# A change to a kernel

A Trainium2 kernel in raw Bass. Each change is traced through the code before it is run; then its result is given, and at the end why.

## The inputs

The reference program's inputs, by name, type and shape:

~~~text
x: float32 [6250, 128]
src: int32 [100000]
dst: int32 [100000]
edge_attr_128: float32 [100000, 128]
edge_attr_16: float32 [100000, 16]
edge_weight: float32 [100000]
L0_gnn_Wm1: float32 [306, 128]
L0_gnn_bm1: float32 [128]
L0_gnn_Wm2: float32 [128, 128]
L0_gnn_bm2: float32 [128]
L0_gnn_Wm3: float32 [128, 128]
L0_gnn_bm3: float32 [128]
L0_gnn_Wu1: float32 [256, 128]
L0_gnn_bu1: float32 [128]
L0_gnn_Wu2: float32 [128, 128]
L0_gnn_bu2: float32 [128]
L0_gnn_Wi1: float32 [128, 128]
L0_gnn_bi1: float32 [128]
L0_gnn_Wi2: float32 [128, 128]
L0_gnn_bi2: float32 [128]
L1_gnn_att_w: float32 [1, 384]
L1_gnn_att_b: float32 [1]
~~~

## The kernel

This version passes the check below. Parts that the changes do not touch are left out, as marked.

~~~python
N, E, H = 6250, 100000, 128
P = 128
NB = 49
NP = NB * P
ME = 512
M = 196
LASTB = E - ME
MASKED = (M * ME - E) // 4
TR = 6400
K = 4
RAD = 50
GRP = 4
W = 128
TOP = NP - W
NE, NGP, NOD, NST = 5, 3, 6, 5
FORCE = None
def edge0(m):
    return min(m * ME, LASTB)
class Plan:
    SEMS = {}
    def __init__(self, nc, ctx, prefix):
        self.nc, self.ctx, self.prefix = nc, ctx, prefix
        self.queues = {k: [] for k in ("pe", "act", "dve", "pool", "sp")}
        self.counts, self.owner = {}, {}
    def op(self, eng, fn, *waits, inc=None, n=1):
        if inc is not None:
            if inc not in self.counts:
                self.SEMS[self.prefix + inc] = self.ctx.enter_context(self.nc.semaphore(self.prefix + inc))
                self.counts[inc], self.owner[inc] = 0, eng
            assert self.owner[inc] == eng, inc
            self.counts[inc] += n
        self.queues[eng].append((fn, [w for w in waits if w is not None], inc, n))
        return self.at(inc) if inc is not None else None
    def at(self, inc):
        return (self.prefix + inc, self.counts[inc]) if inc in self.counts else None
    def run(self, eng, e, seen):
        for fn, waits, inc, n in self.queues[eng]:
            for name, value in waits:
                if seen.get(name, 0) < value:
                    e.wait_ge(self.SEMS[name], value)
                    seen[name] = value
            ins = fn()
            if inc is not None:
                ins.then_inc(self.SEMS[self.prefix + inc], n)
def gnn_kernel(nc, A, out):
# ... lines 46 to 49 left out
    ALU, ACT, AX = mybir.AluOpType, mybir.ActivationFunctionType, mybir.AxisListType
    V, S, T, G, SP = nc.vector, nc.scalar, nc.tensor, nc.gpsimd, nc.sync
    COEFF = -0.5 / (10.0 / 49.0) ** 2
    ctx = ExitStack()
    with ctx:
        pc = Plan(nc, ctx, "c_")
        op = pc.op
        def sb(name, shape, dt=f32):
            return ctx.enter_context(nc.sbuf_tensor(name, shape, dt))
        def dr(name, shape, dt=f32):
            return nc.dram_tensor(name, shape, dt, kind="Internal").ap()
        class Region:
            def __init__(self, name, size):
                self.t, self.size, self.off = sb(name, [P, size]), size, 0
            def take(self, shape, dt=f32):
                n = 1
                for k in shape:
                    n *= k
                words = n if dt != bf16 else n // 2
                assert self.off + words <= self.size
                v = self.t[:, self.off:self.off + words]
                self.off += words
                if dt != f32:
                    v = v.bitcast(dt)
                if len(shape) == 2:
                    v = v.rearrange("p (a b) -> p a b", a=shape[0])
                if len(shape) == 3:
                    v = v.rearrange("p (a b c) -> p a b c", a=shape[0], b=shape[1])
                return v
        banks = [ctx.enter_context(nc.psum_tensor(f"bank{i}", [P, 512], f32)) for i in range(8)]
# ... lines 80 to 85 left out
        thr, wcol, dummy, noff = (cst[:, 256 + i:257 + i] for i in range(4))
# ... lines 87 to 92 left out
        mds = sb("mds", [P, 4, M])
# ... lines 94 to 109 left out
        attw = sb("attw", [P, 3, H])
# ... lines 111 to 118 left out
        ring = Region("ring", 17000)
        zerof = ring.t[:, 17000 - H:17000]
# ... lines 121 to 123 left out
        tabs = {k: [dr(f"tab_{k}{i}", [TR, H]) for i in range(K)] for k in ("s", "h", "d")}
# ... lines 125 to 134 left out
        assert ra.off <= 2 * NP
        stg = [ring.take([2, 2, 3 * H], bf16) for _ in range(NST)]
        stf = [ring.take([2, 256]) for _ in range(NST)]
        ring.off = 0
        def load(dst, src, eng="sp", name="ld"):
            e = {"sp": SP, "act": S}[eng]
            return op(eng, lambda: e.dma_start(dst, src), inc=f"{name}_{eng}", n=16)
        z0 = op("dve", lambda: V.memset(zerof, 0.0), inc="z0")
        zr = op("dve", lambda: V.memset(rows[64:128, :, 1, :], 0), inc="zr")
        for t, v in ((wc[0][:, :], 0.0), (wc[1][:, :], 0.0), (bias3[:, :, :], 0.0), (bm2r[:, :, :], 0.0), (zerob[:, :], 0.0),
                     (onesb[:, :], 1.0), (ones1, 1.0), (bt[:, :, :], 0.0)):
            z1 = op("dve", lambda t=t, v=v: V.memset(t, v), inc="z0")
        for j, nm in enumerate(("bm1", "bm2", "bu1", "bi2")):
            load(brow[0:1, j, :], A["L0_gnn_" + nm].rearrange("(o f) -> o f", o=1), name="brow")
        load(cst[:, :], A["consts"], "act", "cst")
        for u, name in enumerate(("src", "dst")):
            a = A[name]
            for r, (e0, n, p0, j) in enumerate(((0, P, 0, 0), (P * ME, 67, 0, 1), (LASTB, 1, 67, 1))):
                op("sp", lambda a=a, u=u, e0=e0, n=n, p0=p0, j=j: SP.dma_start(
                    rows[p0:p0 + n, u, j, :], a[e0:e0 + n * ME].rearrange("(m e) -> m e", e=ME)), zr, inc="ri" + name, n=16)
        full = NB - 1
        zx = op("dve", lambda: V.memset(x_sb[96:128, full, :], 0.0), inc="z0")
        for b0 in range(0, full, 12):
            op("act", lambda b0=b0: S.dma_start(x_sb[:, b0:b0 + 12, :],
                                                A["x"][b0 * P:(b0 + 12) * P, :].rearrange("(b p) f -> p b f", p=P)),
               inc="lx", n=16)
        op("act", lambda: S.dma_start(x_sb[0:N - full * P, full, :], A["x"][full * P:N, :]), zx, inc="lx", n=16)
        load(wm1a[:, :, :], A["L0_gnn_Wm1"][0:256, :].rearrange("(a p) f -> p a f", p=P))
        load(wm3, A["L0_gnn_Wm3"])
        load(wu1[:, :, :], A["L0_gnn_Wu1"].rearrange("(a p) f -> p a f", p=P))
        load(wu2, A["L0_gnn_Wu2"])
        load(wi1, A["L0_gnn_Wi1"])
        for j, nm in enumerate(("bm3", "bu2", "bi1")):
            load(bcol[:, j:j + 1], A["L0_gnn_" + nm].rearrange("(p o) -> p o", o=1))
        load(wm2[:, :], A["L0_gnn_Wm2"])
        load(wi2[:, :], A["L0_gnn_Wi2"])
        load(attw[:, :, :].rearrange("p a f -> p (a f)"), A["L1_gnn_att_w"].to_broadcast([P, 3 * H]))
        load(attb[:, :], A["L1_gnn_att_b"].rearrange("(o f) -> o f", o=1).to_broadcast([P, 1]))
        for i in range(2):
            op("sp", lambda i=i: SP.dma_start(wc[i][64 * i:64 * i + RAD, :], A["L0_gnn_Wm1"][256:256 + RAD, :]), z1,
               inc="ld_sp", n=16)
        wld, cld = pc.at("ld_sp"), pc.at("cst_act")
        def zero_tables(pl, k):
            for i in range(K):
                for j in range(5):
                    v = tabs[k][i].rearrange("(p r) c -> p (r c)", p=P)[:, j * 1280:(j + 1) * 1280]
                    z = pl.op("sp", lambda v=v: SP.dma_start(
                        v.rearrange("p (a f) -> p a f", f=H),
                        zerof.rearrange("p (o f) -> p o f", o=1).to_broadcast([P, 10, H])), z0, inc="tz", n=16)
            return z
        op("dve", lambda: V.tensor_copy(identb[:, :], ident), cld, inc="c0")
        c0 = op("dve", lambda: V.tensor_copy(iotab[:, :], iota), inc="c0")
        cur, t = brow.rearrange("o a f -> o (a f)"), None
        for k in range(3):
            c1 = op("dve", lambda k=k, cur=cur: V.tensor_copy(bpart[0:1, k, :], cur), t, pc.at("brow_sp"), inc="c1")
            if k < 2:
                nxt = bres[0:1, k, :]
                t = op("dve", lambda k=k, cur=cur, nxt=nxt: V.tensor_tensor(nxt, cur, bpart[0:1, k, :], ALU.subtract), c1,
                       inc="c1")
                cur = nxt
        for k in range(3):
            b3 = op("sp", lambda k=k: SP.dma_start(bias3[k:k + 1, :, :].rearrange("o a f -> o (a f)"), bpart[0:1, k, :]),
                    c1, z1, inc="b3", n=16)
        tcp = {}
        nt = 0
        for u, (k, name) in enumerate((("s", "src"), ("d", "dst"))):
            ri = pc.at("ri" + name)
            r = rows[:, u]
            op("dve", lambda r=r: V.tensor_single_scalar(rlo, r, 127, ALU.bitwise_and), ri, tcp.get("cv"), inc="r0")
            d0 = op("dve", lambda r=r: V.tensor_single_scalar(rhi, r, 7, ALU.logical_shift_right), inc="r0")
            op("dve", lambda: V.tensor_copy(rlf, rlo), d0, tcp.get("pe"), inc="r0")
# ... lines 206 to 217 left out
        cols0 = pc.at("r1")
        w = op("dve", lambda: V.scalar_tensor_tensor(out=mds[:, :, :], in0=hi["s"][:, :, :], scalar=128.0,
                                                     in1=lo["s"][:, :, :], op0=ALU.mult, op1=ALU.add), cols0, inc="r2")
        w2 = op("dve", lambda: V.scalar_tensor_tensor(out=rel[:, :, :], in0=hi["d"][:, :, :], scalar=128.0,
                                                      in1=lo["d"][:, :, :], op0=ALU.mult, op1=ALU.add), inc="r2")
        w = op("dve", lambda: V.tensor_copy(gis[:, :, :], mds[:, :, :]), w, inc="r2")
        w = op("dve", lambda: V.tensor_scalar(mds[:, :, :], mds[:, :, :], dummy, None, ALU.subtract), w, inc="r2")
        op("dve", lambda: V.memset(mds[0:MASKED, :, M - 1], 0.0), w, inc="r2")
        for t in (lo["s"], hi["s"], lo["d"], hi["d"]):
            cols = op("dve", lambda t=t: V.memset(t[0:MASKED, :, M - 1], -1.0), w2, inc="r2")
        op("dve", lambda: V.tensor_reduce(mn, rows[:, 1], AX.X, ALU.min), pc.at("ridst"), inc="r3")
        d = op("dve", lambda: V.tensor_reduce(mx, rows[:, 1], AX.X, ALU.max), inc="r3")
        d = op("dve", lambda: V.tensor_scalar(bs, mn, float(TOP), None, ALU.min), d, inc="r3")
        op("dve", lambda: V.tensor_copy(bsr, bs.rearrange("p (a o) -> p a o", o=1).to_broadcast([P, 2, P])), d, inc="r3")
        d = op("dve", lambda: V.tensor_tensor(mx, mx, bs, ALU.subtract), d, inc="r3")
        d = op("dve", lambda: V.tensor_scalar(mx, mx, float(W - 1), None, ALU.is_gt), d, inc="r3")
        for j, n in ((0, P), (1, M - P)):
            op("pe", lambda j=j, n=n: T.matmul(banks[5][:, j * P:j * P + n], bsr[:, j, :], ident[:, 0:n], start=(j == 0),
# ... lines 236 to 270 left out
        def table_sums(q):
            nq = min(2, NB - 2 * q)
            bk = banks[3 + q % 2]
            for i in range(nq):
                b = 2 * q + i
                op("pe", lambda b=b, i=i: T.matmul(bk[:, i * 256:(i + 1) * 256], xT[:, b * P:(b + 1) * P], wm1a[:, :, :],
                                                   start=(i == 0), stop=False, skip_group_check=True),
                   fr["x", b // 4], fr.get(("f", q - 2)), wld, inc="pq")
                t = op("pe", lambda i=i: T.matmul(bk[:, i * 256 + 128:i * 256 + 256], onesb[:, :], bias3[:, 0, :],
                                                  start=False, stop=True, skip_group_check=True), b3, inc="pq")
            fr["t", q] = t
        def table_first(q):
            nq = min(2, NB - 2 * q)
            sg, src = stg[q % NST], banks[3 + q % 2][:, 0:256 * nq].rearrange("p (i a f) -> p i a f", i=nq, a=2)
            sfv = stf[q % NST][:, 0:nq, :].rearrange("p i (a f) -> p i a f", a=2)
            sgv = sg[:, 0:nq].rearrange("p i a (k f) -> p i a k f", k=3)
            a1 = op("act", lambda: S.copy(sgv[:, :, :, 0, :], src), fr["t", q], pc.at(f"pt{q % NST}"), inc="p1")
            fr["f", q] = op("dve", lambda: V.tensor_tensor(sfv, src, sgv[:, :, :, 0, :], ALU.subtract), a1, inc="p2")
        def table_rest(q):
            nq = min(2, NB - 2 * q)
            sg = stg[q % NST]
            sfv = stf[q % NST][:, 0:nq, :].rearrange("p i (a f) -> p i a f", a=2)
            sgv = sg[:, 0:nq].rearrange("p i a (k f) -> p i a k f", k=3)
            a2 = op("act", lambda: S.copy(sgv[:, :, :, 1, :], sfv), fr["f", q], inc="p1")
            d2 = op("dve", lambda: V.tensor_tensor(sgv[:, :, :, 2, :], sfv, sgv[:, :, :, 1, :], ALU.subtract), a2, inc="p2")
            for j, tb in enumerate((ptab, qtab)):
                op("sp", lambda j=j, tb=tb: SP.dma_start(
                    tb[2 * q * P:(2 * q + nq) * P, :].rearrange("(i p) f -> p i f", p=P), sg[:, 0:nq, j, :]), d2,
                    inc=f"pt{q % NST}", n=16)
# ... lines 300 to 303 left out
        tabdone = [pc.at(f"pt{i}") for i in range(NST)]
# ... lines 305 to 307 left out
        op("pe", lambda: T.matmul(banks[7][:, 0:NB], zerob[:, 0:P], zerob[:, 0:NB], start=True, stop=False,
                                  skip_group_check=True), wready, inc="acc0")
        def tail_norm(pl, state):
            def dv(fn, *w):
                state["dv"] = pl.op("dve", fn, state.get("dv"), *w, inc="nd")
                return state["dv"]
            def ac(fn, *w):
                return pl.op("act", fn, *w, inc="na")
            def rstd(o):
                d = dv(lambda: V.tensor_scalar(o[:, :], mv[:, :, 1], 1e-5, None, ALU.add))
                a = ac(lambda: S.activation(o[:, :], o[:, :], ACT.Sqrt), d)
                return dv(lambda: V.reciprocal(o[:, :], o[:, :]), a)
            return dv, ac, rstd
        def log_scale(dv, ac):
# ... lines 322 to 327 left out
            dv(lambda: V.reciprocal(nb[6][:, :], nb[2][:, :]))
            dv(lambda: V.scalar_tensor_tensor(out=nb[3][:, :], in0=nb[5][:, :], scalar=0.5, in1=nb[6][:, :], op0=ALU.mult,
                                              op1=ALU.mult))
            dv(lambda: V.tensor_tensor(nb[5][:, :], nb[4][:, :], nb[4][:, :], ALU.mult))
            dv(lambda: V.tensor_scalar(nb[6][:, :], nb[5][:, :], 1 / 9, 1 / 7, ALU.mult, ALU.add))
            for c in (1 / 5, 1 / 3, 1.0):
                dv(lambda: V.tensor_tensor(nb[6][:, :], nb[6][:, :], nb[5][:, :], ALU.mult))
                dv(lambda c=c: V.tensor_scalar(nb[6][:, :], nb[6][:, :], c, None, ALU.add))
            dv(lambda: V.tensor_scalar(nb[5][:, :], nb[4][:, :], 0.0625, None, ALU.is_lt))
            dv(lambda: V.tensor_tensor(nb[6][:, :], nb[6][:, :], nb[3][:, :], ALU.subtract))
            dv(lambda: V.tensor_tensor(nb[6][:, :], nb[6][:, :], nb[5][:, :], ALU.mult))
            dv(lambda: V.tensor_tensor(nb[3][:, :], nb[3][:, :], nb[6][:, :], ALU.add))
            for j in range(2):
                dv(lambda j=j: V.tensor_tensor(ab[j][:, :], ab[j][:, :], nb[3][:, :], ALU.mult))
                for k in range(3):
                    dv(lambda j=j, k=k: V.tensor_copy(abp[:, j, k, :], ab[j][:, :]))
                    if k < 2:
                        dv(lambda j=j, k=k: V.tensor_tensor(ab[j][:, :], ab[j][:, :], abp[:, j, k, :], ALU.subtract))
        def image_scale(dv, ac):
            d = dv(lambda: V.tensor_scalar(nb[1][:, :], nb[1][:, :], 1e-30, None, ALU.max))
            a = ac(lambda: S.activation(nb[2][:, :], nb[1][:, :], ACT.Sqrt), d)
            a = ac(lambda: S.activation(nb[4][:, :], nb[2][:, :], ACT.Tanh), a)
            dv(lambda: V.reciprocal(nb[5][:, :], nb[2][:, :]), a)
            dv(lambda: V.tensor_tensor(nb[5][:, :], nb[5][:, :], nb[4][:, :], ALU.mult))
            dv(lambda: V.tensor_scalar(nb[4][:, :], nb[4][:, :], 1e-15, None, ALU.max))
            dv(lambda: V.reciprocal(nb[4][:, :], nb[4][:, :]))
            dv(lambda: V.tensor_scalar(nb[4][:, :], nb[4][:, :], 0.996, 1.0, ALU.mult, ALU.min))
            dv(lambda: V.tensor_tensor(nb[5][:, :], nb[5][:, :], nb[4][:, :], ALU.mult))
        def radial_load(pl, g, wb, free):
            h = GRP // 2
            for half in range(2):
                for c in range(h):
                    e0 = edge0(g * GRP + half * h + c)
                    t = pl.op("sp", lambda half=half, c=c, e0=e0: SP.dma_start(
                        wb[64 * half:64 * half + 64, c, :],
                        A["edge_weight"][e0:e0 + ME].rearrange("(o e) -> o e", o=1).to_broadcast([64, ME])), free,
                        inc=f"wb{g % 2}", n=16)
            return t
        def radial_square(pl, wb, loaded):
            return pl.op("act", lambda: S.activation(wb, wb, ACT.Square, bias=noff), loaded, inc="rsq")
        def radial(pl, wb, rd, a, free):
            return pl.op("act", lambda: S.activation(rd.rearrange("p c (s e) -> p c e s", s=4),
                                                     wb.rearrange("p c (e s) -> p c e s", s=4), ACT.Exp, scale=COEFF), a, free,
                         inc="rex")
        pf = Plan(nc, ctx, "f_")
        fo = pf.op
        rx.off = rt.off = ra.off = ring.off = 0
        gp = [rx.take([4, 3 * H], bf16) for _ in range(NGP)]
        rad = [rx.take([2, ME]) for _ in range(2)]
        wbc = [rx.take([2, ME]) for _ in range(2)]
        qw = [ring.take([3 * H], bf16) for _ in range(3)]
        ea = [ring.take([4, H]) for _ in range(NE)]
        prod = ring.take([4, H])
        ohd = [ring.take([4, W]) for _ in range(NOD)]
        ohl = [ring.take([4, P], bf16) for _ in range(4)]
        ohh = [ring.take([4, P], bf16) for _ in range(4)]
        ohtd = [ring.take([4, P], bf16) for _ in range(3)]
        ohts = [ring.take([8, P], bf16) for _ in range(2)]
        ohlf = [ring.take([4, P]) for _ in range(2)]
        sel = [ring.take([4, P]) for _ in range(2)]
        idf = ring.take([4])
        idx = [ring.take([4], i32) for _ in range(3)]
        mk = ring.take([4, 52])
        oha = [ring.take([4, NB]) for _ in range(2)]
        lg, at = [ring.take([4]) for _ in range(2)], [ring.take([4]) for _ in range(2)]
        bwin = [ring.take([4], bf16) for _ in range(3)]
        at0 = ring.off
        h1 = [ring.take([ME]) for _ in range(2)]
        val = [ring.take([4, H]) for _ in range(2)]
        ring.off = at0
        nu, nt_, nz, nr = [[ring.take([2, H]) for _ in range(2)] for _ in range(4)]
        assert ring.off == at0 + 2048
        rs = [ring.take([4, H]) for _ in range(3)]
        tch = [ra.t[:, i * 2048:(i + 1) * 2048].rearrange("p (k b f) -> p k b f", k=K, b=4) for i in range(3)]
        sup = xT.rearrange("p (b f) -> p b f", b=NB)
        TN = M + 6
        N5 = TN + 29
        PLAIN = N5 + 17 + 3 - M
        items = [("A", m) for m in range(M)] + [("B", m) for m in range(PLAIN)]
        late = 0
        for m in range(PLAIN, M):
            items.append(("BA", m))
            while late * (M - PLAIN) < PLAIN * (m - PLAIN + 1):
                items.append(("T", late))
                late += 1
        k = {}
        free = {}
        tz = zero_tables(pf, "s")
        def base(e, m):
            return e.value_load(baser[0:1, m:m + 1], min_val=0, max_val=TOP)
        z = fo("pool", lambda: G.memset(ra.t[:, :], 0.0), b3, *start, inc="zacc")
        for r in range(4):
            fo("dve", lambda r=r: V.memset(ohh[r], 0.0), *start, *tabdone, inc="zh")
            zh = pf.at("zh")
            k["ohh", r - 4] = fo("dve", lambda r=r: V.memset(ohh[r][:, :, NB:NB + 3], 1.0), zh, inc="zh")
        def prefetch(i):
            if i >= len(items) or items[i][0] == "T":
                return
            m = items[i][1]
            e0, v = edge0(m), ea[i % NE]
            k["ea", i] = fo("sp", lambda: SP.dma_start(
                v, A["edge_attr_128"][e0:e0 + ME, :].rearrange("(p s) f -> p s f", s=4)), *tabdone,
                *k.get(("eafree", i - NE), ()), inc=f"ea{i % NE}", n=16)
        def gather(i):
            if i >= len(items) or items[i][0] != "A":
                return
            m, v, q = items[i][1], gp[i % NGP], qw[i % 3]
            k["qw", i] = fo("sp", lambda: SP.dma_start(q, qtab[bass.ds(base(SP, m), W), :]), *tabdone,
                            k.get(("h1p", i - 3)), inc=f"qw{i % 3}", n=16)
            for s in range(4):
                k["gp", i] = fo("pool", lambda s=s: G.indirect_dma_start(
                    out=v[:, s, :], out_offset=None, in_=ptab[:, :],
                    in_offset=bass.IndirectOffsetOnAxis(ap=gis[:, s, m:m + 1], axis=0)),
                    cols, *tabdone, pc.at("xt"), k.get(("h1p", i - NGP)), inc=f"gp{i % NGP}", n=16)
        def s0(i):
            kind, m = items[i]
            src = "d" if kind == "A" else "s"
            if kind == "A":
                v = ea[i % NE]
                k["dot"] = fo("dve", lambda: V.tensor_tensor(prod, v, attw[:, 2:3, :].to_broadcast([P, 4, H]), ALU.mult),
                              k["ea", i], k.get("ce"), inc="dot")
                k["eafree", i] = [k["dot"]]
            elif kind in ("BA", "T"):
                q = bwin[i % 3]
                k["bw", i] = fo("sp", lambda: SP.dma_start(q, btab[bass.ds(base(SP, m), W), :]), k["btab"],
                                k.get(("gat", i - 3)), inc=f"bw{i % 3}", n=16)
            o, l, h = ohd[i % NOD], ohl[i % 4], ohh[i % 4]
            for s in range(4):
                fo("dve", lambda s=s: V.tensor_scalar(l[:, s, :], iotab[:, :], lo[src][:, s, m:m + 1], None, ALU.is_equal),
                   *k.get(("olfree", i - 4), ()), inc="ol")
            k["oh", i] = fo("dve", lambda: V.tensor_tensor(
                h[:, :, 0:NB], iota[:, 0:NB].rearrange("p (o b) -> p o b", o=1).to_broadcast([P, 4, NB]),
                hi[src][:, :, m:m + 1].to_broadcast([P, 4, NB]), ALU.is_equal), k.get(("ohh", i - 4)),
                *k.get(("ohhfree", i - 4), ()), inc="ol")
            for s in range(4):
                k["od", i] = fo("dve", lambda s=s: V.tensor_scalar(o[:, s, :], iota, rel[:, s, m:m + 1], None, ALU.is_equal),
                                k.get(("odfree", i - NOD)), *start, inc="od")
            if kind == "A":
                k["ce"] = fo("dve", lambda: V.tensor_reduce(ce[:, :, m], prod, AX.X, ALU.add), k["dot"], inc="ce")
        def s1(i):
            kind, m = items[i]
            o, l, h = ohd[i % NOD], ohl[i % 4], ohh[i % 4]
            if kind != "A":
                bk = banks[1][:, :].bitcast(bf16).rearrange("p (a e) -> p a e", a=8)
                n = 4 if kind == "T" else 8
                for s in range(n):
                    w = l[:, s, :] if s < 4 else h[:, s - 4, :]
                    p = fo("pe", lambda s=s, w=w: T.transpose(bk[:, s, :], w, identb[:, :]), k["oh", i], free.get(1), inc="ots")
                ot = ohts[i % 2]
                free[1] = k["ots", i] = fo("act", lambda: S.copy(ot[:, 0:n, :], bk[:, 0:n, :]), p, k.get(("otsfree", i - 2)),
                                           inc="otsc")
            if kind != "B":
# ... lines 480 to 483 left out
                od = ohtd[i % 3]
                free[3] = k["otd", i] = fo("act", lambda: S.copy(od.rearrange("p s e -> p (s e)"), banks[3][:, :]), p2,
                                           k.get(("otdfree", i - 3)), inc="otdc")
            if kind != "T":
                bank, c0_ = (banks[7], 0) if kind == "A" else (banks[0], 0)
                for s in range(4):
                    p = fo("pe", lambda s=s: T.matmul(bank[:, c0_:c0_ + NB], l[:, s, :], h[:, s, 0:NB], start=False, stop=False,
                                                      skip_group_check=True), k["oh", i], inc="cnt")
            k["olfree", i] = [p]
            k["ohhfree", i] = [p]
        def s3c(i):
            if items[i][0] in ("BA", "T"):
                f, l = ohlf[i % 2], ohl[i % 4]
                k["olf", i] = fo("act", lambda: S.copy(f, l), k["oh", i], k.get(("smm", i - 2)), inc="olf")
                k["olfree", i] = k["olfree", i] + [k["olf", i]]
        def s2(i):
# ... lines 500 to 522 left out
            if kind != "T":
# ... lines 524 to 531 left out
                free[2] = k["sel", i] = fo("act", lambda: S.activation(sl.rearrange("p s e -> p (s e)"), banks[2][:, :],
                                                                       ACT.Relu, bias=neg4[:, :]), p, k.get(("rp", i - 2)),
                                           neg4z, inc="sel")
            if kind != "B":
                bw = bwin[i % 3]
                for s in range(4):
                    for u in range(3):
                        fo("pe", lambda s=s, u=u: T.matmul(banks[7][:, s * 52:s * 52 + NB], ot[:, s, :], abp[:, 0, u, :],
                                                           start=(s == 0 and u == 0), stop=(u == 2), skip_group_check=True),
                           k["ots", i], k["abp"], free.get(7), inc="gat")
                for s in range(4):
                    p = fo("pe", lambda s=s: T.matmul(banks[7][:, s * 52 + NB:s * 52 + 52], od[:, s, :], bw[:, 0:3],
                                                      start=False, stop=True, skip_group_check=True), k["otd", i], k["bw", i],
                           inc="gat")
                k["otsfree", i] = k["otdfree", i] = k["gat", i] = p
                lgi = lg[i % 2]
                free[7] = d = fo("dve", lambda: V.tensor_tensor(mk, banks[7][:, 0:208].rearrange("p (s b) -> p s b", s=4),
                                                                h[:, :, 0:52], ALU.mult), p, k.get("mkr"), inc="mk")
                k["mkr"] = d = fo("dve", lambda: V.tensor_reduce(lgi, mk, AX.X, ALU.add), d, k.get(("at", i - 2)), inc="mk")
                k["lg", i] = fo("dve", lambda: V.tensor_tensor(lgi, lgi, ce[:, :, m], ALU.add), d, inc="mk")
        def s2b(i):
            if items[i][0] not in ("BA", "T"):
                return
            lgi, ati, oi, h = lg[i % 2], at[i % 2], oha[i % 2], ohh[i % 4]
            k["at", i] = fo("act", lambda: S.activation(ati, lgi, ACT.Sigmoid, bias=attb[:, :]), k["lg", i],
                            k.get(("oha", i - 2)), inc="at")
            k["oha", i] = fo("dve", lambda: V.tensor_tensor(
                oi, h[:, :, 0:NB], ati.rearrange("p (s o) -> p s o", o=1).to_broadcast([P, 4, NB]), ALU.mult), k["at", i],
                k.get(("smm", i - 2)), inc="oha")
            k["ohhfree", i] = k.get(("ohhfree", i), []) + [k["oha", i]]
        def s3(i):
            kind, m = items[i]
            if kind == "A":
                hh, v, bi = h1[i % 2], val[i % 2], (2, 6)[i % 2]
                bk = banks[bi]
                fo("pe", lambda: T.matmul(bk[:, :], onesb[:, :], bm2r[:, :, :].rearrange("p s f -> p (s f)"), start=True,
                                          stop=False, skip_group_check=True), free.get(bi), inc="h2p")
                for s in range(4):
                    p = fo("pe", lambda s=s: T.matmul(bk[:, s * P:(s + 1) * P], hh[:, s * P:(s + 1) * P], wm2[:, :],
                                                      start=False, stop=True, skip_group_check=True), k["h1", i], inc="h2p")
                k["h2p", i] = p
                free[bi] = k["h2", i] = fo("act", lambda: S.activation(v.rearrange("p s f -> p (s f)"), bk[:, :], ACT.Silu),
                                          p, k.get(("w", i - 2)), inc="h2")
                return
            if kind == "T":
                return
            v, o, sl, r, ix = ea[i % NE], ohd[i % NOD], sel[i % 2], rs[state["nsc"] % 3], idx[state["nsc"] % 3]
            j = state["nsc"]
            state["nsc"] += 1
            for s in range(4):
                fo("pe", lambda s=s: T.matmul(banks[4][:, 0:W], v[:, s, :], o[:, s, :], start=(s == 0), stop=(s == 3),
                                              skip_group_check=True), k["ea", i], k["od", i], *free.get(4, ()), inc="rp")
            for s in range(4):
                fo("pe", lambda s=s: T.matmul(banks[4][:, 128 + s:129 + s], sl[:, s, :], wcol, start=False, stop=True,
                                              skip_group_check=True), k["sel", i], inc="rp")
            p1 = pf.at("rp")
            for s in range(4):
                p = fo("pe", lambda s=s: T.matmul(banks[5][:, s * P:(s + 1) * P], sl[:, s, :], v[:, s, :], start=(s == 0),
                                                  stop=True, skip_group_check=True), free.get(5), inc="rp")
            k["rp", i] = k["odfree", i] = p
            k["eafree", i] = [p]
            gone = [k.get(("sc", j - 3, s)) for s in range(4)]
            free[5] = a = fo("act", lambda: S.copy(r.rearrange("p s f -> p (s f)"), banks[5][:, :]), p, *gone, inc="rs")
            k["idf"] = d = fo("dve", lambda: V.scalar_tensor_tensor(out=idf, in0=banks[4][:, 128:132], scalar=thr,
                                                                    in1=mds[:, :, m], op0=ALU.is_lt, op1=ALU.mult), p1,
                              k.get("idx"), inc="idf")
            k["idx"] = x = fo("dve", lambda: V.tensor_scalar(ix, idf, dummy, None, ALU.add), d, *gone, inc="idx")
            def add():
                w = acce[:, bass.ds(base(V, m), W)]
                return V.tensor_tensor(w, w, banks[4][:, 0:W], ALU.add)
            k["acce"] = e = fo("dve", add, p1, z, k.get("acce"), inc="acce")
            free[4] = [d, e]
            for s in range(4):
                tb = tabs["s"][s]
                k["sc", j, s] = fo("pool", lambda s=s, tb=tb: G.indirect_dma_start(
                    out=tb[:, :], out_offset=bass.IndirectOffsetOnAxis(ap=ix[:, s:s + 1], axis=0), in_=r[:, s, :],
                    in_offset=None, compute_op=ALU.add), a, x, tz, k.get(("sc", j - 1, s)), inc=f"sc{s}", n=16)
        def s4(i):
            kind, m = items[i]
            if kind != "A":
                return
            v, o = val[i % 2], ohd[i % NOD]
            for s in range(4):
                p = fo("pe", lambda s=s: T.matmul(banks[4][:, 0:W], v[:, s, :], o[:, s, :], start=(s == 0), stop=(s == 3)),
                       k["h2", i], *free.get(4, ()), inc="w")
            k["w", i] = k["wlast"] = k["odfree", i] = p
        def s4b(i):
            m = items[i][1]
            if items[i][0] != "A":
                return
            def add():
                w = acch[:, bass.ds(base(V, m), W)]
                return V.tensor_tensor(w, w, banks[4][:, 0:W], ALU.add)
            k["acch"] = d = fo("dve", add, k["w", i], z, k.get("acch"), inc="acch")
            free[4] = [d]
        def s4s(i):
            if items[i][0] in ("BA", "T"):
                f, oi = ohlf[i % 2], oha[i % 2]
                for s in range(4):
                    k["smm", i] = k["sdone"] = fo("pe", lambda s=s: T.matmul(
                        banks[0][:, 98:147], f[:, s, :], oi[:, s, :], start=False, stop=False, skip_group_check=True),
                        k["olf", i], k["oha", i], inc="smm")
        pairs = [list(range(2 * j, min(2 * j + 2, NB))) for j in range(25)]
        def n0(j):
            bl = pairs[j]
            for u, b in enumerate(bl):
                fo("pe", lambda u=u, b=b: T.matmul(banks[3][:, u * P:(u + 1) * P], xT[:, b * P:(b + 1) * P], wu1[:, 0, :],
                                                   start=(u == 0), stop=False, skip_group_check=True), free.get(3), k["acch"],
                   inc="n0")
                fo("pe", lambda u=u: T.matmul(banks[3][:, u * P:(u + 1) * P], onesb[:, :], bias3[:, 2, :], start=False,
                                              stop=False, skip_group_check=True), inc="n0")
                p = fo("pe", lambda u=u, b=b: T.matmul(banks[3][:, u * P:(u + 1) * P], acch[:, b * P:(b + 1) * P], w31[:, :],
                                                       start=False, stop=True, skip_group_check=True), inc="n0")
            t = nz[j % 2]
            for u, b in enumerate(bl):
                d = fo("dve", lambda u=u, b=b: V.scalar_tensor_tensor(
                    out=t[:, u, :], in0=vbc[:, :], scalar=acc[:, 1, b:b + 1], in1=banks[3][:, u * P:(u + 1) * P], op0=ALU.mult,
                    op1=ALU.add), p, k["cntd"], k.get(("nu", j - 2)), k["wlast"], inc="nz")
            free[3] = d
            o, n = nu[j % 2], len(bl)
            k["nu", j] = fo("act", lambda: S.activation(o[:, 0:n, :], t[:, 0:n, :], ACT.Silu), d, k.get(("n1", j - 2)),
                            inc="nu")
        def n1(j):
            bl, o, t = pairs[j], nu[j % 2], nt_[j % 2]
            for u in range(len(bl)):
                p = fo("pe", lambda u=u: T.transpose(banks[6][:, u * P:(u + 1) * P], o[:, u, :], ident), k["nu", j],
                       free.get(6), inc="n1")
            k["n1", j] = p
            n = len(bl)
            free[6] = k["nt", j] = fo("dve", lambda: V.tensor_copy(t[:, 0:n, :], banks[6][:, 0:n * P].rearrange(
                "p (u f) -> p u f", u=n)), p, k.get(("n2", j - 2)), inc="nt")
        def n2(j):
            n, t, r = len(pairs[j]), nt_[j % 2], nr[j % 2]
            k["n2", j] = p = fo("pe", lambda: T.matmul(banks[7][:, 0:n * P], w21[:, :], t[:, 0:n, :], start=True, stop=True),
                                k["nt", j], free.get(7), inc="n2")
            free[7] = k["nr", j] = fo("act", lambda: S.activation(r[:, 0:n, :], banks[7][:, 0:n * P].rearrange(
                "p (u f) -> p u f", u=n), ACT.Silu, bias=b21[:, :]), p, k.get(("n3", j - 2)), inc="nr")
# ... lines 669 to 686 left out
        def n5(b):
            d = fdv(lambda: V.tensor_scalar(x_sb[:, b, :], x_sb[:, b, :], mv[:, b, 0:1], nb[0][:, b:b + 1], ALU.subtract,
                                            ALU.mult))
            fdv(lambda: V.tensor_tensor_reduce(out=junk, in0=x_sb[:, b, :], in1=x_sb[:, b, :], scale=1.0, scalar=0.0,
                                               op0=ALU.mult, op1=ALU.add, accum_out=nb[1][:, b:b + 1]))
            for j in range(2):
                fdv(lambda j=j: V.tensor_tensor_reduce(out=junk, in0=x_sb[:, b, :], in1=attw[:, j, :], scale=1.0, scalar=0.0,
                                                       op0=ALU.mult, op1=ALU.add, accum_out=ab[j][:, b:b + 1]))
        def nodes(t):
            if t == TN:
                k["cntd"] = fo("dve", lambda: V.tensor_copy(acc[:, 1, :], banks[7][:, 0:NB]), pf.at("cnt"), inc="cntd")
                free[7] = k["cntd"]
                for b0 in range(0, full, 12):
                    fo("sp", lambda b0=b0: SP.dma_start(x_sb[:, b0:b0 + 12, :], A["x"][b0 * P:(b0 + 12) * P, :].rearrange(
                        "(b p) f -> p b f", p=P)), k["h1p", M - 1], k["rad", M // GRP - 1], inc="x", n=16)
                zz = fo("dve", lambda: V.memset(x_sb[96:128, full, :], 0.0), k["h1p", M - 1], k["rad", M // GRP - 1],
                        inc="cntd")
                k["x"] = fo("sp", lambda: SP.dma_start(x_sb[0:N - full * P, full, :], A["x"][full * P:N, :]), zz, inc="x",
                            n=16)
            for c, f in ((3, n3), (2, n2), (1, n1), (0, n0)):
                if 0 <= t - TN - c < 25:
                    f(t - TN - c)
            if t == N5 - 1:
                frstd(nb[0])
            if N5 <= t < N5 + 17:
                for b in range(3 * (t - N5), min(3 * (t - N5) + 3, NB)):
                    n5(b)
            if t == N5 + 17:
                log_scale(fdv, fac)
                d = k["abp"] = fdv(lambda: V.tensor_copy(bt[:, :, 0:3], abp[:, 1, :, :].rearrange("p k b -> p b k")))
                k["btab"] = fo("sp", lambda: SP.dma_start(btab.rearrange("(b p) c -> p b c", p=P), bt[:, :, :]), d, inc="bt",
                               n=16)
        def radials(t):
            g, r = divmod(t + 6, GRP)
            if r == 0 and 0 <= g < M // GRP:
                k["wb", g] = radial_load(pf, g, wbc[g % 2], k.get(("rad", g - 2)) or pc.at("xt"))
            g, r = divmod(t + 2, GRP)
            if r == 0 and 0 <= g < M // GRP:
                k["rsq", g] = radial_square(pf, wbc[g % 2], k["wb", g])
            g, r = divmod(t + 1, GRP)
            if r == 0 and 0 <= g < M // GRP:
                k["rad", g] = radial(pf, wbc[g % 2], rad[g % 2], k["rsq", g], k.get(("radused", g - 2)))
        st6, junk = sb("st6", [P, 2, 6]), prod[:, 0, :]
        neg4 = sb("neg4", [P, 1])
        neg4z = fo("dve", lambda: V.memset(neg4[:, :], -4.0), inc="neg4")
        ni = len(items)
        ATT, ROW, ALL = ("BA", "T"), ("B", "BA"), ("A", "B", "BA", "T")
        STAGES = ((6, ("A",), s4), (3, ATT, s3c), (0, ALL, s0), (6, ("A",), s4b), (3, ROW, s3), (4, ATT, s4s), (5, ("A",), s3), (3, ATT, s2b),
                  (3, ("A",), s2), (2, ("B", "BA", "T"), s2), (1, ALL, s1))
        for t in range(-6, ni + 7):
            for c, kinds, f in STAGES:
                if 0 <= t - c < ni and items[t - c][0] in kinds:
                    f(t - c)
            nodes(t)
            radials(t)
            if t + 1 >= 0:
                prefetch(t + 1)
            if t >= 0:
                gather(t)
        dv, ac, rstd = fdv, fac, frstd
        state["dv"] = pf.at("acce")
        dv(lambda: V.tensor_copy(acc[:, 0, :], banks[0][:, 0:NB]), pf.at("cnt"), pf.at("smm"), k.get("idx"), k.get("mkr"))
        dv(lambda: V.tensor_scalar(rcnt[:, :, :], acc[:, 0:2, :], 1.0, None, ALU.max))
        dv(lambda: V.reciprocal(rcnt[:, :, :], rcnt[:, :, :]))
        dv(lambda: V.tensor_scalar(acc[:, 2, :], banks[0][:, 98:147], 1.0, None, ALU.add))
        dv(lambda: V.tensor_tensor(nb[3][:, :], nb[3][:, :], acc[:, 2, :], ALU.mult))
        ready = state["dv"]
        sq = None
        sdone = [k["sc", M - 1, s] for s in range(4)]
        for q in range(13):
            n = min(4, NB - 4 * q)
            tc_ = tch[q % 3]
            for i in range(K):
                tt = fo("sp", lambda i=i, q=q, n=n, tc_=tc_: SP.dma_start(
                    tc_[:, i, 0:n, :], tabs["s"][i][4 * q * P:(4 * q + n) * P, :].rearrange("(b p) f -> p b f", p=P)),
                    *sdone, ready, k.get(("tc", q - 3)), inc=f"tc{q % 3}", n=16)
            bk, bd = banks[1 + q % 2], banks[5 + q % 2]
# ... lines 764 to 772 left out
            for u in range(n):
                b = 4 * q + u
                d = fo("dve", lambda u=u, b=b, bd=bd: V.tensor_scalar(sup[:, b, :], bd[:, u * P:(u + 1) * P],
                                                                      rcnt[:, 1, b:b + 1], None, ALU.mult), p2, inc="f1")
            k["fm", q] = d
            for u in range(n):
                b = 4 * q + u
                e = fo("dve", lambda u=u, b=b: V.scalar_tensor_tensor(
                    out=sup[:, b, :], in0=x_sb[:, b, :], scalar=nb[3][:, b:b + 1], in1=sup[:, b, :], op0=ALU.mult, op1=ALU.add),
                    d, inc="f1")
            for u in range(n):
                b = 4 * q + u
                k["fs", q] = e2 = fo("dve", lambda u=u, b=b, bk=bk: V.scalar_tensor_tensor(
                    out=sup[:, b, :], in0=bk[:, u * P:(u + 1) * P], scalar=rcnt[:, 0, b:b + 1], in1=sup[:, b, :], op0=ALU.mult,
                    op1=ALU.add), p, e, inc="f1")
            for u in range(n):
                b = 4 * q + u
                sq = fo("act", lambda b=b: S.activation(prod[:, 1, :], sup[:, b, :], ACT.Square, accum_out=nb[1][:, b:b + 1]),
                        e2, sq, inc="fq")
        state["dv"] = e2
# ... lines 793 to 821 left out
        def body(name, e):
            seen = {}
            pc.run(name, e, seen)
            e.wait_ge(Plan.SEMS[flag[0]], flag[1])
            ok = e.value_load(baser[0:1, M:M + 1], min_val=0, max_val=1)
            with e.If(ok == 1):
                pf.run(name, e, dict(seen))
            with e.Else():
                pg.run(name, e, dict(seen))
        @block.sync
        def _(e):
            body("sp", e)
        @block.gpsimd
        def _(e):
            body("pool", e)
        @block.scalar
        def _(e):
            body("act", e)
        @block.vector
        def _(e):
            body("dve", e)
        @block.tensor
        def _(e):
            body("pe", e)
_INS = ['x', 'src', 'dst', 'edge_attr_128', 'edge_weight', 'L0_gnn_Wm1', 'L0_gnn_bm1', 'L0_gnn_Wm2', 'L0_gnn_bm2',
# ... lines 847 to 861 left out
def kernel(**inputs):
# ... lines 863 to 868 left out
    for name in _INS + ["consts"]:
        a = consts() if name == "consts" else _np.ascontiguousarray(inputs[name])
        arrays[f"in_{name}"] = a
        args[name] = nc.dram_tensor(f"in_{name}", a.shape, _mybir.dt.from_np(a.dtype), kind="ExternalInput").ap()
    out = nc.dram_tensor("out_0", (6250, 128), _mybir.dt.float32, kind="ExternalOutput").ap()
# ... lines 874 to 877 left out
~~~

## The check

Each version is built for the chip and then run in the instruction-level simulator with its race detector on. The run must end, and the outputs must be finite and agree with the reference within bounds. A version can fail by a data race, a semaphore race, a deadlock, NaN or inf, wrong values, a read of memory that it has not written, or a refusal by the build. The simulator fills memory that was never written with NaN and refuses most reads of bytes that still belong to an earlier tile.

## Change 1, to the kernel above

~~~diff
--- before.py
+++ after.py
@@ -174,14 +174,12 @@
             op("sp", lambda i=i: SP.dma_start(wc[i][64 * i:64 * i + RAD, :], A["L0_gnn_Wm1"][256:256 + RAD, :]), z1,
                inc="ld_sp", n=16)
         wld, cld = pc.at("ld_sp"), pc.at("cst_act")
-        def zero_tables(pl, k):
-            for i in range(K):
-                for j in range(5):
-                    v = tabs[k][i].rearrange("(p r) c -> p (r c)", p=P)[:, j * 1280:(j + 1) * 1280]
-                    z = pl.op("sp", lambda v=v: SP.dma_start(
-                        v.rearrange("p (a f) -> p a f", f=H),
-                        zerof.rearrange("p (o f) -> p o f", o=1).to_broadcast([P, 10, H])), z0, inc="tz", n=16)
-            return z
+        def table_zeros(k):
+            def piece(i, j):
+                v = tabs[k][i].rearrange("(p r) c -> p r c", p=P)[:, j * 10:(j + 1) * 10, :]
+                return lambda pl: pl.op("sp", lambda: SP.dma_start(
+                    v, zerof.rearrange("p (o f) -> p o f", o=1).to_broadcast([P, 10, H])), z0, inc="tz", n=16)
+            return [piece(i, j) for i in range(K) for j in range(5)]
         op("dve", lambda: V.tensor_copy(identb[:, :], ident), cld, inc="c0")
         c0 = op("dve", lambda: V.tensor_copy(iotab[:, :], iota), inc="c0")
         cur, t = brow.rearrange("o a f -> o (a f)"), None
@@ -376,7 +374,7 @@
         rad = [rx.take([2, ME]) for _ in range(2)]
         wbc = [rx.take([2, ME]) for _ in range(2)]
         qw = [ring.take([3 * H], bf16) for _ in range(3)]
-        ea = [ring.take([4, H]) for _ in range(NE)]
+        ea = [ring.take([4, H + 1]) for _ in range(NE)]
         prod = ring.take([4, H])
         ohd = [ring.take([4, W]) for _ in range(NOD)]
         ohl = [ring.take([4, P], bf16) for _ in range(4)]
@@ -397,7 +395,7 @@
         ring.off = at0
         nu, nt_, nz, nr = [[ring.take([2, H]) for _ in range(2)] for _ in range(4)]
         assert ring.off == at0 + 2048
-        rs = [ring.take([4, H]) for _ in range(3)]
+        rs = [ring.take([4, H + 1]) for _ in range(3)]
         tch = [ra.t[:, i * 2048:(i + 1) * 2048].rearrange("p (k b f) -> p k b f", k=K, b=4) for i in range(3)]
         sup = xT.rearrange("p (b f) -> p b f", b=NB)
         TN = M + 6
@@ -412,7 +410,10 @@
                 late += 1
         k = {}
         free = {}
-        tz = zero_tables(pf, "s")
+        for v in ea:
+            wready5 = fo("dve", lambda v=v: V.tensor_copy(v[:, :, H:H + 1], wcol.rearrange(
+                "p (o b) -> p o b", o=1).to_broadcast([P, 4, 1])), *start, *tabdone, inc="wv")
+        zeroing = table_zeros("s")
         def base(e, m):
             return e.value_load(baser[0:1, m:m + 1], min_val=0, max_val=TOP)
         z = fo("pool", lambda: G.memset(ra.t[:, :], 0.0), b3, *start, inc="zacc")
@@ -426,7 +427,7 @@
             m = items[i][1]
             e0, v = edge0(m), ea[i % NE]
             k["ea", i] = fo("sp", lambda: SP.dma_start(
-                v, A["edge_attr_128"][e0:e0 + ME, :].rearrange("(p s) f -> p s f", s=4)), *tabdone,
+                v[:, :, 0:H], A["edge_attr_128"][e0:e0 + ME, :].rearrange("(p s) f -> p s f", s=4)), *tabdone,
                 *k.get(("eafree", i - NE), ()), inc=f"ea{i % NE}", n=16)
         def gather(i):
             if i >= len(items) or items[i][0] != "A":
@@ -444,7 +445,7 @@
             src = "d" if kind == "A" else "s"
             if kind == "A":
                 v = ea[i % NE]
-                k["dot"] = fo("dve", lambda: V.tensor_tensor(prod, v, attw[:, 2:3, :].to_broadcast([P, 4, H]), ALU.mult),
+                k["dot"] = fo("dve", lambda: V.tensor_tensor(prod, v[:, :, 0:H], attw[:, 2:3, :].to_broadcast([P, 4, H]), ALU.mult),
                               k["ea", i], k.get("ce"), inc="dot")
                 k["eafree", i] = [k["dot"]]
             elif kind in ("BA", "T"):
@@ -579,33 +580,34 @@
             j = state["nsc"]
             state["nsc"] += 1
             for s in range(4):
-                fo("pe", lambda s=s: T.matmul(banks[4][:, 0:W], v[:, s, :], o[:, s, :], start=(s == 0), stop=(s == 3),
+                fo("pe", lambda s=s: T.matmul(banks[4][:, 0:W], v[:, s, 0:H], o[:, s, :], start=(s == 0), stop=(s == 3),
                                               skip_group_check=True), k["ea", i], k["od", i], *free.get(4, ()), inc="rp")
-            for s in range(4):
-                fo("pe", lambda s=s: T.matmul(banks[4][:, 128 + s:129 + s], sl[:, s, :], wcol, start=False, stop=True,
-                                              skip_group_check=True), k["sel", i], inc="rp")
             p1 = pf.at("rp")
             for s in range(4):
-                p = fo("pe", lambda s=s: T.matmul(banks[5][:, s * P:(s + 1) * P], sl[:, s, :], v[:, s, :], start=(s == 0),
-                                                  stop=True, skip_group_check=True), free.get(5), inc="rp")
+                dst = banks[5][:, s * (H + 1):(s + 1) * (H + 1)] if s < 3 else banks[4][:, W:W + H + 1]
+                p = fo("pe", lambda s=s, dst=dst: T.matmul(dst, sl[:, s, :], v[:, s, :], start=(s == 0), stop=True,
+                                                           skip_group_check=True), k["sel", i], wready5, free.get(5),
+                       inc="rp")
             k["rp", i] = k["odfree", i] = p
             k["eafree", i] = [p]
             gone = [k.get(("sc", j - 3, s)) for s in range(4)]
-            free[5] = a = fo("act", lambda: S.copy(r.rearrange("p s f -> p (s f)"), banks[5][:, :]), p, *gone, inc="rs")
-            k["idf"] = d = fo("dve", lambda: V.scalar_tensor_tensor(out=idf, in0=banks[4][:, 128:132], scalar=thr,
-                                                                    in1=mds[:, :, m], op0=ALU.is_lt, op1=ALU.mult), p1,
-                              k.get("idx"), inc="idf")
-            k["idx"] = x = fo("dve", lambda: V.tensor_scalar(ix, idf, dummy, None, ALU.add), d, *gone, inc="idx")
+            free[5] = fo("act", lambda: S.copy(r[:, 0:3, :].rearrange("p s f -> p (s f)"), banks[5][:, 0:3 * (H + 1)]), p,
+                         *gone, k.get(("idf", j - 3)), inc="rs")
+            a = fo("act", lambda: S.copy(r[:, 3, :], banks[4][:, W:W + H + 1]), inc="rs")
             def add():
                 w = acce[:, bass.ds(base(V, m), W)]
                 return V.tensor_tensor(w, w, banks[4][:, 0:W], ALU.add)
             k["acce"] = e = fo("dve", add, p1, z, k.get("acce"), inc="acce")
-            free[4] = [d, e]
+            k["idf", j] = d = fo("dve", lambda: V.scalar_tensor_tensor(
+                out=idf.rearrange("p (s o) -> p s o", o=1), in0=r[:, :, H:H + 1], scalar=thr, in1=mds[:, :, m:m + 1],
+                op0=ALU.is_lt, op1=ALU.mult), a, k.get("idx"), inc="idf")
+            k["idx"] = x = fo("dve", lambda: V.tensor_scalar(ix, idf, dummy, None, ALU.add), d, *gone, inc="idx")
+            free[4] = [a, e]
             for s in range(4):
                 tb = tabs["s"][s]
                 k["sc", j, s] = fo("pool", lambda s=s, tb=tb: G.indirect_dma_start(
-                    out=tb[:, :], out_offset=bass.IndirectOffsetOnAxis(ap=ix[:, s:s + 1], axis=0), in_=r[:, s, :],
-                    in_offset=None, compute_op=ALU.add), a, x, tz, k.get(("sc", j - 1, s)), inc=f"sc{s}", n=16)
+                    out=tb[:, :], out_offset=bass.IndirectOffsetOnAxis(ap=ix[:, s:s + 1], axis=0), in_=r[:, s, 0:H],
+                    in_offset=None, compute_op=ALU.add), a, x, k["tz"], k.get(("sc", j - 1, s)), inc=f"sc{s}", n=16)
         def s4(i):
             kind, m = items[i]
             if kind != "A":
@@ -739,6 +741,8 @@
                     f(t - c)
             nodes(t)
             radials(t)
+            if 8 <= t < 8 + 4 * len(zeroing) and t % 4 == 0:
+                k["tz"] = zeroing[(t - 8) // 4](pf)
             if t + 1 >= 0:
                 prefetch(t + 1)
             if t >= 0:
~~~

### Trace

1. The diff, in order.
 - `zero_tables` becomes `table_zeros`: 20 closures on SP, semaphore `tz`, source `zerof`.
 - `ea` rows grow to 129 words, and so do `rs` rows.
 - New DVE copies put `wcol` into column H of each `ea` slot (semaphore `wv`).
 - The `ea` load, the `dot` product and the scatter now slice `0:H`.
 - In `s3` the four `wcol` matmuls go. The `rp` row matmuls produce 129 columns, three in bank 5 and the fourth in bank 4.
 - There are two `rs` copies, `idf` reads `r`, and `free[4]` becomes `[a, e]`.
 - The zeroing DMAs are issued in the main loop from t = 8.

2. Does the ring still clear `zerof`, which starts at word 17000 - 128 = 16872?
 - qw 576, ea 5 x 516 = 2580, prod 512, ohd 3072, ohl 1024, ohh 1024: running total 8788.
 - ohtd 768, ohts 1024, ohlf 1024, sel 1024: 12628.
 - idf 4, idx 12, mk 208, oha 392, lg and at 16, bwin 6: 13266.
 - h1 and val 2048: 15314. rs 3 x 516 = 1548: 16862.
 The end is ten words (40 bytes) below `zerof`, so later zeroing still reads zeros.

3. Zeroing bytes. `tabs[k][i]` is [6400, 128], so r = 50 and the pieces j = 0..4 take rows 0..9 to 40..49 of each partition, the same bytes as columns 0..1279 and so on. Trips: t = 8 gives piece 0, t = 44 piece 9, t = 84 piece 19 (84 < 88). The first B item is i = 196 and reaches `s3` at t = 199, so `k["tz"]` then holds 20 x 16 = 320. A wait for the whole total leaves no partial-count ambiguity. The only printed call of `zero_tables` is replaced; calls in lines 793 to 821, if any, are left out.

4. The new `ea` column. `wready5` writes column 128 of all four rows in five slots, waiting on `*start, *tabdone`. These words lie under the old `stg` area (words 0 to 3840), whose last readers are the `pt` DMAs, which `tabdone` covers. The edge load writes only `0:H`, so the column is never overwritten. `wcol` sits in `cst`; DVE already waited on `cld` before `identb`. The row matmuls wait on `wready5`, the last of the five `wv` increments. No first read of unwritten data appears here.

5. Arithmetic of the 129th column. It is sl.T @ wcol, the same product as the deleted matmul. In bank 5, s = 0, 1, 2 occupy columns 0..128, 129..257, 258..386, all below 512; s = 0 has start and the others find clear bits. In bank 4, s = 3 occupies columns 128..256 with start false. The first `rp` matmul of the same item starts on bank 4, and the Trainium skill's PSUM page states that this clears the bits of the whole 2 KiB bank, so s = 3 overwrites. Values hold.

6. The `rs` copies and `idf`. The first ACT copy waits on `p`, which counts the s = 3 matmul, and on `*gone` and `k["idf", j-3]`, so slot j % 3 is free of its scatters and of the DVE read. The second follows on ACT, and its count `a` includes the first. `idf` waits on `a`. Its operands are [P, 4, 1] on all sides. Scatter waits on `a`, `x`, `k["tz"]`. The row contents are ordered.

7. Who else touches bank 4? The lines in `s3`:
 - PE: four matmuls into `banks[4][:, 0:W]`, then `p1 = pf.at("rp")`.
 - PE: s = 0, 1, 2 into bank 5, then s = 3 into `banks[4][:, W:W + H + 1]`.
 - DVE: `add` reads `banks[4][:, 0:W]`, with waits `p1, z, k.get("acce")`.
 Take the first B item and let the `rp` count before it be R = 0. Then p1 = 4, and p = 8 after s = 3. DVE `add` may start at `rp` >= 4. The s = 3 matmul waits on `k["sel", i]`, `wready5`, `free.get(5)`, none of which is this `add`. Does any other wait order them?

8. From DVE towards PE: the PE queue's only wait naming `acce` is `free[4] = [a, e]`, taken by the first matmul of the next bank 4 group. It names the previous item's `e`, not this one's. From PE towards DVE: this item's `add` precedes `idf` on the DVE queue, so the wait on `a`, which would imply `rp` >= 8, comes after `add`. DVE work ahead of it belongs to earlier stages and cannot wait on this item's `p`. So the PE write of columns 128..256 and the DVE read of columns 0..127 of the same bank, over all 128 partitions, have no order. A middle item repeats the pattern with R = 8j, p1 = 8j + 4, p = 8j + 8, and so does the last.

9. Is a disjoint column range enough to close this? The Trainium skill's PSUM page says no: two engines on one bank and quadrant collide whether they touch the same bytes or disjoint columns, and PSUM must be guarded by bank. The removed block mattered here: previously all bank 4 writes, the `wcol` columns included, came before `p1`, so `add` started after the last one. Now a bank 4 write falls after the count on which `add` is released.

10. A second pair in the same bank. ACT `a` copies `banks[4][:, W:W + H + 1]` after `p`; DVE `add` reads `banks[4][:, 0:W]` after `p1`. ACT does not wait on `acce`, and `add` does not wait on `rs`. The PSUM page counts a ScalarE read against a VectorE read of the same bank among the collisions. Formerly both readers of bank 4 in `s3`, `idf` and `add`, were on DVE.

11. Remaining places. The next group's start on bank 4 waits on `a` and `e`, so overwriting is ordered. Bank 5 reuse waits on `free[5]`. `idf` reuse waits on `k.get("idx")`. No cycle forms: `a` depends only on PE and old scatters, `idx` on `a`, scatter on `idx`.

12. Weighing. Space, values, slots and zeroing close on printed lines. The open fault is bank 4: the s = 3 matmul against the `acce` read, met at the first B item, followed by the ACT and DVE reads of the same bank. Actual overlap in time depends on the schedule, since three bank 5 matmuls stand between, but no wait excludes it. The forecast is a data race in the form of a PSUM bank conflict.

Verdict before the run: it fails with a data race (chance of passing: 25 in 100).

### Result

The version failed with a data race.

~~~text
PsumBankConflict: PSUM bank conflict (core 0): DVE READ(bank4) and the earlier PE WRITE(bank4) both use PSUM bank 4, partitions 0-31, and nothing orders them: the earlier instruction is PE instruction #6683 and engine DVE is only synchronized with PE instructions through #6679.
Prior Instruction I-45416 :  PE Matmult out=[dt.float32@bank4_set+128:[[512, 128], [1, 129]]] in=[dt.float32@ring_set+1479:[[17000, 128], [1, 129]], dt.float32@ring_set+11988:[[17000, 128], [1, 128]]] start_tensor_calc=False stop_tensor_calc=True tile_size=(128, 128) tile_position=(0, 0)  update:S[f_rp]++1
Current Instruction I-25786 : DVE TensorTensor out=[dt.float32@ra_set:R[DVE_tmp_25791][[12544, 128], [1, 128]]] in=[dt.float32@ra_set:R[DVE_tmp_25791][[12544, 128], [1, 128]], dt.float32@bank4_set:[[512, 128], [1, 128]]] op=AluOpType.add  update:S[f_acce]++1
~~~

## Trying a fix

Steps 7 to 10 found this. PE #6683, writing 129 columns from `bank4_set+128`, is the s = 3 row matmul; DVE, counted through #6679, has only `p1`. The cure must order `add` after that write and after ACT's bank 4 copy; waiting on `a` supplies both.

~~~diff
--- before.py
+++ after.py
@@ -583,5 +583,4 @@
                 fo("pe", lambda s=s: T.matmul(banks[4][:, 0:W], v[:, s, 0:H], o[:, s, :], start=(s == 0), stop=(s == 3),
                                               skip_group_check=True), k["ea", i], k["od", i], *free.get(4, ()), inc="rp")
-            p1 = pf.at("rp")
             for s in range(4):
                 dst = banks[5][:, s * (H + 1):(s + 1) * (H + 1)] if s < 3 else banks[4][:, W:W + H + 1]
@@ -598,5 +597,5 @@
                 w = acce[:, bass.ds(base(V, m), W)]
                 return V.tensor_tensor(w, w, banks[4][:, 0:W], ALU.add)
-            k["acce"] = e = fo("dve", add, p1, z, k.get("acce"), inc="acce")
+            k["acce"] = e = fo("dve", add, a, z, k.get("acce"), inc="acce")
             k["idf", j] = d = fo("dve", lambda: V.scalar_tensor_tensor(
                 out=idf.rearrange("p (s o) -> p s o", o=1), in0=r[:, :, H:H + 1], scalar=thr, in1=mds[:, :, m:m + 1],
~~~

`a` counts the second ACT copy, which follows the first and its wait on `p`, so all five bank 4 matmuls and the ACT read precede `add`; `free[4] = [a, e]` still guards reuse. No cycle forms, because every wait names an operation planned earlier. Space is unchanged. The remaining risk is a second fault in a left-out line or in the new column layout that the stop at the first conflict hid. Chance of passing: 85 in 100.

The patched version passed the check.

The pass confirms that no unordered access remains that the check reports; the patched version was not run on a chip. The patch cures the fault and keeps all of the change. It gives up an overlap: `add` no longer runs beside the row matmuls and the `rs` copies, and through the first copy it also waits for `*gone`. The text before the run says that the cure must place `add` after the write and the copy; that is too strict. With `add` planned before the s = 3 matmul and that matmul waiting on its count, both pairs would be ordered the other way round (not run). The printed lines show no other place to mend.

## Why change 1 failed

The rule is the PSUM page's: two engines on one bank and quadrant at once collide, even in disjoint columns, so each access must be ordered, before or after, against every other engine's access to the same bank and quadrant. The `add` wait on `p1` also stood in the passing kernel. It was safe there because the `wcol` matmuls into bank 4 were issued before `p1` was taken. A chip would raise the error and likely read wrong data whenever the two overlap in time (not run).

The trace in hindsight. The forecast was right. Steps 7 and 8 decided it.

Step 8 has one false detail: "It names the previous item's `e`". For the first three "B" items it does not. At t = 199, 200 and 201 `s4b` of items 193, 194 and 195 runs before row `s3` and sets `free[4] = [d]`, so items 196 to 198 wait on an `acch` count. The finding stands.

Step 11 is too narrow where it says that `a` depends only on PE and old scatters: the first `rs` copy also waits on the DVE count `k.get(("idf", j - 3))`, as step 6 says. That count belongs to an older item, so there is still no cycle.

The second pair, in step 10, the ACT copy against `add`, is a real unordered pair by the code, which the message does not name. In the patched version `add` waits on the count of that copy, so both pairs are ordered. Step 3 leaves calls in omitted lines open.

To carry over. When an access to a PSUM bank is added or moved, check that a wait orders it, before or after, against every other engine's accesses to the same bank and quadrant, reads against reads and disjoint columns included. Where a reader waits on a semaphore value taken in the middle of a group, a write to that bank placed after that value is not covered by the wait.
